# A change to a kernel

A Trainium2 kernel in raw Bass. Each change is traced through the code before it is run; then its result is given, and at the end why.

## The inputs

From the reference program:

~~~python
kernel_name = 'mk_recurrent_d1_jaxref_r8_ce7b84'
~~~

The reference program's inputs, by name, type and shape:

~~~text
L0_attn_x: float32 [8, 512, 128]
L0_attn_A: float32 [64, 64]
L0_attn_dt_A: float32 []
L0_attn_B_w: float32 [64, 128]
L0_attn_B_b: float32 [64]
L0_attn_C_w: float32 [64, 128]
L0_attn_C_b: float32 [64]
L0_attn_D_w: float32 [128, 64]
L0_attn_D_b: float32 [128]
L0_attn_conv_w: float32 [128, 1, 3]
L0_attn_conv_b: float32 [128]
L0_attn_gate_w: float32 [256, 128]
L0_attn_gate_b: float32 [256]
L0_attn_ln_in_g: float32 [128]
L0_attn_ln_in_b: float32 [128]
L0_attn_ln_st_g: float32 [64]
L0_attn_ln_st_b: float32 [64]
L0_ffn_ln_gamma: float32 [128]
L0_ffn_ln_beta: float32 [128]
L0_ffn_abel_w: float32 [128, 128]
L0_ffn_abel_b: float32 [128]
L0_ffn_moe_gate_w: float32 [128, 8]
L0_ffn_moe_gate_b: float32 [8]
L0_ffn_ew1: float32 [8, 128, 256]
L0_ffn_eb1: float32 [8, 256]
L0_ffn_ew2: float32 [8, 256, 128]
L0_ffn_eb2: float32 [8, 128]
L0_ffn_gens: float32 [3, 128, 128]
L0_ffn_gc_w: float32 [256, 1]
L0_ffn_gc_b: float32 [1]
~~~

## The kernel

This version passes the check below. Parts that the changes do not touch are left out, as marked.

~~~python
from contextlib import ExitStack
import concourse.bass as bass
from concourse import mybir
ALU = mybir.AluOpType
ACT = mybir.ActivationFunctionType
AX_X = mybir.AxisListType.X
F32 = mybir.dt.float32
BF16 = mybir.dt.bfloat16
I32 = mybir.dt.int32
P = 128
EPS = 1e-5
SCALE_STEPS = 5
# ... lines 13 to 16 left out
SEG = 16
# ... lines 18 to 20 left out
FIRST_STEP = 12
# ... lines 22 to 32 left out
def build(nc, I, out):
    NB, T, H = I["L0_attn_x"].shape
    S = I["L0_attn_A"].shape[0]
    E, _, F = I["L0_ffn_ew1"].shape
# ... lines 37 to 39 left out
    NS = NB * SUB
    L = T // SEG
# ... lines 42 to 53 left out
    with ExitStack() as ctx:
        sems = {}
        def sem(name):
            if name not in sems:
                sems[name] = ctx.enter_context(nc.semaphore(name))
            return sems[name]
        def sb(name, shape, dt=F32):
            return ctx.enter_context(nc.sbuf_tensor(name, shape, dt))
        banks = [ctx.enter_context(nc.psum_tensor(f"bank{i}", [P, 512], F32)) for i in range(8)]
        ident = sb("ident", [P, P])
        ones = sb("ones", [P, P])
# ... lines 65 to 67 left out
        earlier = sb("earlier", [P, P])
        restart = sb("restart", [P, E, 2, NS])
# ... lines 70 to 73 left out
        rank = sb("rank", [P, NS, E])
# ... lines 75 to 78 left out
        col = {n: cols[:, i:i + 1] for i, n in enumerate(names)}
        conv_w = cols[:, 10:13]
        conv_w1 = cols[:, 13:14]
# ... lines 82 to 96 left out
        xT = sb("xT", [P, NB, T])
        gi = sb("gi", [P, NB, T])
# ... lines 99 to 105 left out
        bias_all3 = sb("bias3", [P, 2, SUB, P], BF16)
        bias3 = bias_all3[0:3]
        D_b3, gate_b3 = (bias3[:, i].rearrange("a s h -> a (s h)") for i in range(2))
        ones_all3 = sb("ones3", [P, P], BF16)
# ... lines 110 to 112 left out
        mgb_all = bcast[:, 2 * P:2 * P + E]
        bias_src = sb("bias_src", [S, 2, P])
        bias_all = sb("bias_all", [P, 3, S])
# ... lines 116 to 118 left out
        B_wT = sb("B_wT", [P, S])
# ... lines 120 to 133 left out
        Mx = sb("Mx", [S, S])
        pick = sb("pick", [S, 2, P])
        Mrep = sb("Mrep", [P, 2, S])
        AbC = sb("AbC", [S, S])
# ... lines 138 to 140 left out
        X = sb("X", [P, NS, P])
# ... lines 142 to 144 left out
        xaT = sb("xaT", [P, NB, T])
        Dv = sb("Dv", [P, L, S])
# ... lines 147 to 178 left out
        N_W = 21
# ... lines 180 to 182 left out
        lg, oh1, oh2, rest = (records[:, i * NS * E:(i + 1) * NS * E].rearrange("p (q e) -> p q e", e=E) for i in range(4))
        hits, places = (records[:, i * NS * E:(i + 2) * NS * E].rearrange("p (e j q) -> p e j q", e=E, j=2) for i in (4, 6))
# ... lines 185 to 198 left out
        row_shift_i = sb("row_shift_i", [P, TILES], I32)
        token_rows_i = sb("token_rows_i", [P, TILES], I32)
# ... lines 201 to 210 stand in the diff
            def load(dst, src, name="weights_loaded"):
                sp.dma_start(dst, src).then_inc(sem(name), 16)
# ... lines 213 to 254 left out
            sp.wait_ge(sem("sort_tables"), 1)
            sp.wait_ge(sem("eb2_stored"), 16)
            sp.dma_start(experts[0:3, :, F + K * W + K:], eb2_parts.rearrange("e a w -> a e w")).then_inc(sem("eb2_stored"), 16)
        def front_gpsimd(pool):
# ... lines 259 to 296 left out
            pool.tensor_copy(row_number, iota_i[:, 0:NS].unsqueeze(2)).then_inc(sem("sort_tables"), 1)
# ... lines 298 to 317 left out
            t.then_inc(sem("bias3_ready"), 1)
            pool.wait_ge(sem("affine"), NB)
            pool.tensor_copy(xpad[:, L + 1, 0:P - 1], xpad[:, 1, 1:P]).then_inc(sem("edges"), 1)
            pool.wait_ge(sem("edges"), 1)
            pool.memset(xpad[:, L + 1, SEG - 1:P:SEG], 0.0).then_inc(sem("edges"), 1)
            pool.tensor_copy(xpad[:, 0, 1:P], xpad[:, L, 0:P - 1]).then_inc(sem("edges"), 1)
# ... lines 324 to 327 left out
            for j in range(2):
                pool.tensor_copy(eb2_part[:, j, 0:W], x).then_inc(sem("eb2_parts"), 1)
                pool.wait_ge(sem("eb2_parts"), 2 * j + 1)
                pool.tensor_tensor(eb2_rest[:, j], x, eb2_part[:, j, 0:W], ALU.subtract).then_inc(sem("eb2_parts"), 1)
                pool.wait_ge(sem("eb2_parts"), 2 * j + 2)
# ... lines 333 to 342 stand in the diff
            def ew2_transposes(q):
                if q == 0:
# ... lines 345 to 348 left out
            def gate_in(i):
                pe.wait_ge(sem("conv"), i + 1)
                if i < 2:
                    pe.wait_ge(sem("ew2T_copied"), i + 1)
# ... lines 353 to 372 stand in the diff
                for k in range(K):
                    t = pe.matmul(banks[1 + e % 2][:, k * W:(k + 1) * W], ew2T[:, e, k, :], Rall[:, :], start=True, stop=True)
                t.then_inc(sem("ew2_rotated"), 1)
            def router(n):
# ... lines 377 to 383 stand in the diff
                t.then_inc(sem("router"), 1)
            pe.wait_ge(sem("expm_loaded"), 48)
# ... lines 386 to 390 left out
            pe.matmul(banks[2][0:S, 0:1], ones[0:1, 0:S], dt_row, start=True, stop=True).then_inc(sem("expm_in"), 1)
            for k in range(TAYLOR - 1, 0, -1):
# ... lines 393 to 405 left out
                if k == 3:
                    pe.wait_ge(sem("weights_loaded"), 16 * N_W)
                    pe.transpose(banks[7][:, 464:464 + E], eb2[:, :], ident[0:E, 0:E])
                    pe.transpose(banks[7][:, 480:480 + E * K], eb1_rows[:, :], ident[0:E * K, 0:E * K])
# ... lines 410 to 422 stand in the diff
                pe.wait_ge(sem("squared_T"), k + 1)
# ... lines 424 to 426 left out
                for m in range(4):
# ... lines 428 to 488 stand in the diff
                part = slice(i * NS // 4, (i + 1) * NS // 4)
# ... lines 490 to 493 left out
            def affine(n):
                act.wait_ge(sem("zT"), n + 1)
# ... lines 496 to 502 stand in the diff
                act.activation(conv_tile(n), xpad[:, n * SUB + 1:(n + 1) * SUB + 1, :], ACT.Identity, bias=col["conv_b"], scale=conv_w1)\
                   .then_inc(sem("conv_centre"), 1)
            def gate(i):
                act.wait_ge(sem("gate_in"), i + 1)
                act.activation(gi[:, conv_order[i], :], banks[3 + i % 2][:, :], ACT.Tanh, scale=0.5, bias=half_gate_b).then_inc(sem("gate_read"), 1)
            def rotated_copy(e):
                act.wait_ge(sem("ew2_rotated"), e + 1)
                act.copy(experts[:, e, F:F + K * W], banks[1 + e % 2][:, 0:K * W]).then_inc(sem("ew2r_ready"), 1)
            act.wait_ge(sem("small_T"), 1)
            act.copy(gate_wT[:, :, :], banks[0][:, 0:2 * P].rearrange("p (j h) -> p j h", j=2))
            act.copy(B_wT[:, :], banks[0][:, 2 * P:2 * P + S]).then_inc(sem("small_copied"), 1)
# ... lines 514 to 517 left out
            act.copy(D_wT[S:P, 1, :], banks[0][S:P, 384:512]).then_inc(sem("small_copied"), 1)
# ... lines 519 to 522 left out
            act.activation(tmp, var, ACT.Sqrt, bias=eps_col[:, :]).then_inc(sem("std_ready"), 1)
            act.wait_ge(sem("var_ready"), 2)
            act.activation(tmp, tmp2, ACT.Sqrt, bias=eps_col[:, :]).then_inc(sem("std_ready"), 1)
# ... lines 526 to 530 left out
            act.copy(eb2T[:, :], banks[7][:, 464:464 + E]).then_inc(sem("rows_copied"), 1)
# ... lines 532 to 537 stand in the diff
                else:
# ... lines 539 to 578 stand in the diff
            steps = {"norm_step": 0, "matrix_step": 0, "routing_step": 0}
            def step(ins, name):
                steps[name] += 1
                ins.then_inc(sem(name), 1)
                dve.wait_ge(sem(name), steps[name])
# ... lines 584 to 589 left out
            def z_tile(n):
                for s in range(SUB):
                    q = n * SUB + s
                    t = dve.tensor_scalar(z_rows[:, q, :], X[:, q, :], rz[:, q:q + 1], nmz[:, q:q + 1], ALU.mult, ALU.add)
                t.then_inc(sem("z_ready"), 1)
            def conv(*tiles):
                for i in tiles:
                    n = conv_order[i]
                    dve.wait_ge(sem("conv_centre"), i + 1)
                    if n == NB - 1:
                        dve.wait_ge(sem("edges"), 2)
                    elif n == 0:
                        dve.wait_ge(sem("edges"), 4)
                    else:
                        dve.wait_ge(sem("affine"), n + 2)
                    o = conv_tile(n)
                    dve.scalar_tensor_tensor(out=o, in0=xpad[:, n * SUB:(n + 1) * SUB, :], scalar=conv_w[:, 0:1], in1=o, op0=ALU.mult, op1=ALU.add)\
                       .then_inc(sem("conv_before"), 1)
                for i in tiles:
                    n = conv_order[i]
                    o = conv_tile(n)
# ... lines 611 to 625 stand in the diff
                    dve.tensor_tensor(mean, st[:, :, 1], st[:, :, 4], ALU.add)
                    dve.tensor_tensor(tmp, st[:, :, 1], st[:, :, 4], ALU.subtract)
                    step(dve.tensor_tensor(var, st[:, :, 2], st[:, :, 5], ALU.add), "norm_step")
# ... lines 629 to 653 left out
            half = 0.5 ** SCALE_STEPS
# ... lines 655 to 658 left out
            dve.tensor_scalar(XT[0:S, 3, 0:S], banks[1][0:S, 384:384 + S], dt_col, half, ALU.mult, ALU.mult).then_inc(sem("expm_arg"), 1)
            dve.wait_ge(sem("expm_arg"), 1)
            dve.scalar_tensor_tensor(out=EX, in0=XE, scalar=1.0 / TAYLOR, in1=ident4, op0=ALU.mult, op1=ALU.add).then_inc(sem("taylor"), 1)
            for k in range(TAYLOR - 1, 0, -1):
# ... lines 663 to 665 left out
                elif k >= 3:
                    norm_statistics(5 - k)
                elif k == 2:
# ... lines 669 to 742 stand in the diff
            step(dve.tensor_reduce(rows_e, totals, AX_X, ALU.add), "routing_step")
            step(dve.tensor_scalar(tiles_e, rows_e, 1.0 / ROWS, 0.498, ALU.mult, ALU.add), "routing_step")
            step(dve.tensor_scalar(tiles_e, tiles_e, 8388608.0, None, ALU.add), "routing_step")
            step(dve.tensor_scalar(tiles_e, tiles_e, -8388608.0, None, ALU.add), "routing_step")
            step(dve.tensor_tensor_scan(ends_e.rearrange("p h e -> p (h e)"), restart_e[:, :, :].rearrange("p h e -> p (h e)"),
                                        tiles_e.rearrange("p h e -> p (h e)"), 0.0, ALU.mult, ALU.add), "routing_step")
            step(dve.tensor_tensor(first_e, ends_e, tiles_e, ALU.subtract), "routing_step")
            step(dve.tensor_scalar(first_e, first_e, float(ROWS), -1.0, ALU.mult, ALU.add), "routing_step")
            step(dve.tensor_tensor(last_e[:, 0], first_e, totals[:, :, :, 0], ALU.add), "routing_step")
            dve.tensor_tensor(last_e[:, 1], first_e, rows_e, ALU.add)
            dve.tensor_tensor(shift_e[:, :, 0, :].rearrange("p e h -> p h e"), first_e, sums[:, :, :, 0], ALU.add)
            step(dve.tensor_tensor(shift_e[:, :, 1, :].rearrange("p e h -> p h e"), last_e[:, 0], sums[:, :, :, 1], ALU.add), "routing_step")
            all_places = places[:, :, :, :].rearrange("p e j (h q) -> p (e j h) q", h=HALVES)
            step(dve.tensor_tensor(all_places, all_places, shift_e[:, :, :, :].rearrange("p e j h -> p (e j h)").unsqueeze(2).broadcast_to([P, 2 * HALVES * E, Q]), ALU.add), "routing_step")
            for j, (one, chosen) in enumerate(((oh1, hits1), (oh2, hits2))):
                dve.tensor_tensor(one, places[:, :, j, :].rearrange("p e q -> p q e"), chosen, ALU.mult).then_inc(sem("own_place"), 1)
            for j, one in enumerate((oh1, oh2)):
                dve.wait_ge(sem("own_place"), j + 1)
# ... lines 761 to 770 stand in the diff
                                   tile_at[:, :, :].unsqueeze(3).broadcast_to([P, HALVES, HALF_TILES, E - 1]), ALU.is_le), "routing_step")
            step(dve.tensor_reduce(expert_f[:, :, :], past, AX_X, ALU.add), "routing_step")
            dve.tensor_copy(expert_of[:, :], expert_f[:, :, :].rearrange("p h t -> p (h t)")).then_inc(sem("tiles_known"), 1)
            for i in range(2):
                step(dve.tensor_tensor(beyond, last_e[:, i].unsqueeze(2).broadcast_to([P, HALVES, HALF_TILES, E]),
                                       slot_at[:, :, :].unsqueeze(3).broadcast_to([P, HALVES, HALF_TILES, E]), ALU.is_lt), "routing_step")
                step(dve.tensor_reduce(row_shift[:, i], beyond, AX_X, ALU.add), "routing_step")
# ... lines 778 to 795 stand in the diff
            cubic(dve, y_now, z_now, y_now, "root", 1, MAGIC_LINEAR, MAGIC_CONST)
# ... lines 797 to 810 left out
        start_now, new_old, kept_old, secant_x, secant_y = (starts[:, i] for i in range(5))
# ... lines 812 to 959 left out
        def vector_round(dve, r):
            def step(turn, count, prev, u, d):
                dve.wait_ge(sem("state"), turn)
                dve.transpose(wT[:, :], prev).then_inc(sem("state_T"), 1)
                exact_root(count, prev, rs[:, u:u + 1])
                dve.wait_ge(sem("product"), turn)
                dve.scalar_tensor_tensor(out=ring[:, u, :], in0=psY, scalar=rs[:, u:u + 1], in1=d, op0=ALU.mult, op1=ALU.add)\
                   .then_inc(sem("state"), 1)
# ... lines 968 to 993 left out
            dve.tensor_tensor(ring[:, 0, :], psY, Dv[:, 0, :], ALU.add).then_inc(sem("state"), 1)
            for k in range(1, UNROLL):
                if k == HALF:
                    dve.wait_ge(sem("stored"), r * (2 * L // HALF) + 4)
                step(at + k + 1, r * L + k, ring[:, k - 1, :], k, Dv[:, k, :])
            with dve.Fori(1, L // UNROLL) as j:
                for u in range(UNROLL):
                    if u % HALF == 0:
                        dve.wait_ge(sem("stored"), r * (2 * L // HALF) + j * 4 + 2 * (u // HALF) + 2)
                    dve.wait_ge(sem("state"), at + j * UNROLL + u + 1)
                    dve.tensor_copy(ends[:, :], Dv[:, ds(j * UNROLL + u, 1), :].squeeze(1)).then_inc(sem("d_copied"), 1)
                    dve.wait_ge(sem("d_copied"), r * (L - UNROLL) + (j - 1) * UNROLL + u + 1)
# ... lines 1006 to 1009 left out
            dve.tensor_scalar(ends[:, :], last, Rho[:, L:L + 1], None, ALU.mult).then_inc(sem("state_T"), 1)
            dve.wait_ge(sem("product"), at + PER)
            dve.wait_ge(sem("stored"), (r + 1) * (2 * L // HALF) + 2)
# ... lines 1013 to 1043 left out
        STEPS = (L - FIRST_STEP) + (ROUNDS - 1) * L
        def round_of(t):
            r, k = divmod(t + FIRST_STEP, L)
# ... lines 1047 to 1069 stand in the diff
            return banks[1 + g % 2][:, 0:F]
        def out_bank(g):
# ... lines 1072 to 1084 left out
        def factor_part(dve, n, part):
# ... lines 1086 to 1090 left out
            elif part == 1:
                dve.wait_ge(sem("factor"), factors_before(n) + 1)
                dve.tensor_reduce(u, products, AX_X, ALU.add).then_inc(sem("factor"), 1)
# ... lines 1094 to 1105 left out
        def value_part(dve, n, i):
            _, _, _, a, rest_g = factors(n)
# ... lines 1108 to 1127 left out
        def summed_part(dve, n, s):
            _, _, _, _, twice_g = factors(n)
# ... lines 1130 to 1172 left out
        def scalar_mix(act, n, t):
            _, u, th, _, _ = factors(n)
# ... lines 1175 to 1232 left out
        def state_affine(act, again, n):
            act.wait_ge(sem("cs_T"), NB * again + n + 1)
            act.activation(csT[:, 2 * n:2 * n + 2, :], bank_in[:, 0:2 * P].rearrange("p (k n) -> p k n", k=2), ACT.Identity,
                           scale=col["ln_st_g"], bias=col["ln_st_b"]).then_inc(sem("state_affine"), 1)
# ... lines 1237 to 1288 left out
        def summed_at(t):
            for n in range(SUMMED, NB):
                if 0 <= t - MIX_AT[n] < SUB:
                    return n, t - MIX_AT[n]
            return None
        def tail_at(t, first):
            n, off = divmod(t - LAST - first, SUB)
            return n if off == 0 and 0 <= n < NB else None
        with nc.Block() as block:
            @block.tensor
            def _(pe):
# ... lines 1300 to 1310 left out
                def abel_transposes(n):
                    pe.wait_ge(sem("abel"), n + 1)
                    pe.wait_ge(sem("gate"), n + 1)
# ... lines 1314 to 1317 left out
                def C_proj(n):
# ... lines 1319 to 1321 left out
                    pe.matmul(bank_side[:, :], C_wT[:, :, :].rearrange("p a n -> p (a n)"), xaT[:, n, :], start=True, stop=True).then_inc(sem("C_proj"), 1)
# ... lines 1323 to 1329 left out
                def layer1(g):
                    w, _, _, _ = record_of(g)
# ... lines 1332 to 1336 left out
                def layer2(g):
                    _, w, _, bias = record_of(g)
# ... lines 1339 to 1344 left out
                    pe.matmul(o, ones_all3[:, :], bias, start=False, stop=True).then_inc(sem("rows_done"), 1)
# ... lines 1346 to 1359 left out
                def keep_warm(times, bank):
                    for _ in range(times):
                        pe.matmul(banks[bank][:, :], ones_all3[:, :], bias_all3[:, 1].rearrange("p s h -> p (s h)"), start=True, stop=True)
                front_tensor(pe)
                pe.wait_ge(sem("eb2_copied"), 1)
                pe.wait_ge(sem("ew2r_ready"), E)
# ... lines 1366 to 1386 stand in the diff
                            rows_transpose(j)
                        if j >= 3:
                            layer2(j - 3)
                    if t in ABEL_AT:
# ... lines 1391 to 1414 left out
            def _(act):
                def C_rows(n):
                    act.wait_ge(sem("C_proj"), n + 1)
                    for a in range(2):
                        half = slice(a * S, (a + 1) * S)
# ... lines 1420 to 1422 left out
                def abel_gelu(n):
# ... lines 1424 to 1426 left out
                    act.activation(abel_now, bank_pre[:, :].rearrange("p (s h) -> p s h", s=SUB), ACT.Gelu, bias=abel_b_col).then_inc(sem("abel"), 1)
                def gate_tanh(n):
                    act.wait_ge(sem("gate_pre"), n + 1)
                    act.activation(gi[:, n, :], bank_side[:, :], ACT.Tanh, scale=0.5).then_inc(sem("gate"), 1)
                def abel_copies(n):
# ... lines 1432 to 1437 left out
                    act.activation(dot_h[:, q + 3:q + 4], bank_side[:, P:W], ACT.Identity, scale=0.5, bias=half_gc_b).then_inc(sem("abel_rows"), 1)
                def rows_transposed(g):
# ... lines 1440 to 1442 left out
                    act.activation(rows_T[:, g % 2, :], bank_in[:, 0:P], ACT.Identity, scale=col["ln_gamma"], bias=col["ln_beta"]).then_inc(sem("rows_T"), 1)
                def gelus(g):
                    _, _, bias, _ = record_of(g)
# ... lines 1446 to 1458 left out
                act.activation(neg_half[:, :], ident[:, :], ACT.Identity, scale=-0.5).then_inc(sem("neg_half"), 1)
                for t in range(STEPS + 12):
# ... lines 1461 to 1481 left out
                    n = tail_at(t, 6)
                    if n is not None:
                        state_affine(act, 0, n)
                fallback(act, None, scalar_redo)
# ... lines 1486 to 1491 stand in the diff
                    if n is not None:
                        scaled_by_C(dve, 0, n)
                    n = tail_at(t, 11)
                    if n is not None:
# ... lines 1496 to 1522 left out
            def _(pool):
# ... lines 1524 to 1564 left out
            def _(sp):
# ... lines 1566 to 1592 left out
                sp.wait_ge(sem("ew2r_ready"), E)
# ... lines 1594 to 1619 left out
def kernel(**inputs):
# ... lines 1621 to 1625 left out
    arrays, I = {}, {}
    for name in _INS:
# ... lines 1628 to 1631 left out
        I[name] = nc.dram_tensor(f"in_{name}", a.shape, _mybir.dt.from_np(a.dtype), kind="ExternalInput").ap()
# ... lines 1633 to 1636 left out
~~~

## The check

Each version is built for the chip and then run in the instruction-level simulator with its race detector on. The run must end, and the outputs must be finite and agree with the reference within bounds. A version can fail by a data race, a semaphore race, a deadlock, NaN or inf, wrong values, a read of memory that it has not written, or a refusal by the build. The simulator fills memory that was never written with NaN and refuses most reads of bytes that still belong to an earlier tile. The race detector takes semaphore waits and drains, with what follows from them, as order. Queue order serves between TensorE's matmuls and transposes, except in the row-tile case below; on another engine it does not order a compute instruction's write after an earlier compute instruction's read, whatever the distance. It also counts as data races, when nothing orders them, two engines on one PSUM bank and 32-partition quadrant, reads included; two matmuls from different row tiles of one tiling mode into one bank and quadrant; and two Pool instructions in which different Q7 cores both read or both write the same 16 partitions, the cores being counted from each operand's start partition. A wait on an engine's compute instruction covers its earlier compute instructions. Most reads of SBUF or PSUM bytes last written under another tensor's name are refused, padding included.

## Change 1, to the kernel above

~~~diff
--- before.py
+++ after.py
@@ -201,10 +201,28 @@
         top = sb("top", [P, 6, NS])
         m1, m2, r_1, r_2, tw, margin = (top[:, i, :] for i in range(6))
         w1, w2 = weights[:, :, 0], weights[:, :, 1]
-        conv_order = list(range(1, NB)) + [0]
-        group_order = [1, 2, 3, 0]
+        conv_order = list(range(1, NB - 1)) + [0, NB - 1]
+        group_order = [1, 2, 0, 3]
         def per_expert(ap):
             return ap.unsqueeze(2).broadcast_to([P, NS, E])
+        def B_bank(i):
+            return (banks[5], banks[3], banks[5], banks[4])[i]
+        def B_half(pe, i, half):
+            g = group_order[i]
+            for k in range(4 * half, 4 * half + 4):
+                x = gi[:, 2 * g + k // 4, (k % 4) * P:(k % 4 + 1) * P]
+                t = pe.matmul(B_bank(i)[:, k * S:(k + 1) * S], x, B_wT[:, :], start=True, stop=True)
+            if half:
+                t.then_inc(sem("B_proj"), 1)
+        def gated(dve, i):
+            n = conv_order[i]
+            dve.wait_ge(sem("gate_read"), i + 1)
+            dve.scalar_tensor_tensor(out=gi[:, n, :], in0=gi[:, n, :], scalar=1.0, in1=xaT[:, n, :], op0=ALU.add, op1=ALU.mult).then_inc(sem("gated"), 1)
+        def B_copy(dve, i):
+            g = group_order[i]
+            dve.wait_ge(sem("B_proj"), i + 1)
+            dve.tensor_tensor(Dv[:, g * 8:g * 8 + 8, :], B_bank(i)[:, :].rearrange("p (k n) -> p k n", n=S),
+                              bias_all[:, 2, :].unsqueeze(1).broadcast_to([P, 8, S]), ALU.add).then_inc(sem("B_copied"), 1)
         def conv_tile(n):
             return xaT[:, n, :].rearrange("p (k n) -> p k n", k=SUB)
         def front_sync(sp):
@@ -333,10 +351,16 @@
                 x = eb2_rest[:, j]
             pool.tensor_copy(eb2_part[:, 2, 0:W], x).then_inc(sem("eb2_parts"), 1)
         def front_tensor(pe):
+            def own_rows(n):
+                if n % 2:
+                    pe.wait_ge(sem("odd_rows"), n // 2 + 1)
+                else:
+                    pe.wait_ge(sem("even_rows"), n // 2 + 1)
             def z_transposes(n):
                 pe.wait_ge(sem("z_ready"), n + 1)
                 if n >= 2:
-                    pe.wait_ge(sem("zT_used"), n - 1)
+                    pe.wait_ge(sem("affine"), n - 1)
+                    own_rows(n - 2)
                 for s in range(SUB):
                     t = pe.transpose(banks[7 * (n % 2)][:, s * P:(s + 1) * P], z_rows[:, n * SUB + s, :], ident[:, :])
                 t.then_inc(sem("zT"), 1)
@@ -353,20 +377,19 @@
                 else:
                     pe.wait_ge(sem("gate_read"), i - 1)
                 pe.matmul(banks[3 + i % 2][:, :], gate_wT[:, 1, :], xaT[:, conv_order[i], :], start=True, stop=True).then_inc(sem("gate_in"), 1)
-            def tokens_product(bank, src, w, i, name):
-                g = group_order[i]
-                for k in range(8):
-                    x = src[:, 2 * g + k // 4, (k % 4) * P:(k % 4 + 1) * P]
-                    t = pe.matmul(banks[bank][:, k * S:(k + 1) * S], x, w, start=True, stop=True)
-                t.then_inc(sem(name), 1)
             def B_product(i):
-                pe.wait_ge(sem("gated"), min(2 * i + 3, NB))
-                if i >= 2:
-                    pe.wait_ge(sem("B_copied"), i - 1)
-                elif i == 0:
+                if i == 0:
+                    pe.wait_ge(sem("gated"), 3)
                     pe.wait_ge(sem("ew2T_copied"), 3)
                     pe.wait_ge(sem("B_centred"), 1)
-                tokens_product(5 * (1 - i % 2), gi, B_wT[:, :], i, "B_proj")
+                else:
+                    pe.wait_ge(sem("gated"), 5)
+                    pe.wait_ge(sem("gate_read"), NB - 1)
+                B_half(pe, i, 0)
+                B_half(pe, i, 1)
+            def keep_clock(times):
+                for _ in range(times):
+                    pe.matmul(banks[2][:, :], ones_all3[:, :], bias_all3[:, 1].rearrange("p s h -> p (s h)"), start=True, stop=True)
             def ew2_rotation(e):
                 if e >= 2:
                     pe.wait_ge(sem("ew2r_ready"), e - 1)
@@ -377,7 +400,7 @@
                 if n == 0:
                     pe.wait_ge(sem("small_loaded"), 32)
                     pe.wait_ge(sem("ew2T_copied"), 4)
-                pe.wait_ge(sem("zT_used"), n + 1)
+                own_rows(n)
                 for q in range(n * SUB, (n + 1) * SUB):
                     x = xT[:, n, (q % SUB) * P:(q % SUB + 1) * P]
                     t = pe.matmul(banks[6][:, q * E:(q + 1) * E], x, router_w[:, :], start=True, stop=True)
@@ -410,13 +433,15 @@
                     pe.matmul(banks[7][:, 0:2 * P], ones[0:1, :], gc_w_row, start=True, stop=True)
                     pe.matmul(banks[7][:, 2 * P:2 * P + E], ones[0:1, :], mgb_row, start=True, stop=True)
                     pe.matmul(banks[7][:, 2 * P + E:2 * P + E + 1], ones[0:1, :], gc_b_row, start=True, stop=True).then_inc(sem("rows_all"), 1)
+                if k == 1:
+                    pe.wait_ge(sem("small_copied"), 2)
+                    z_transposes(0)
             pe.wait_ge(sem("taylor"), TAYLOR)
             for m in range(4):
                 t = pe.transpose(banks[2][:, m * P:(m + 1) * P], EX[:, m, :], ident[:, :])
             t.then_inc(sem("exp_T"), 1)
-            pe.wait_ge(sem("small_copied"), 2)
-            z_transposes(0)
             pe.wait_ge(sem("rows_copied"), 1)
+            z_transposes(1)
             for k in range(SCALE_STEPS):
                 if k:
                     pe.wait_ge(sem("squared"), k)
@@ -428,61 +453,51 @@
                     t = pe.matmul(banks[2][:, m * P:(m + 1) * P], EX[:, m, :], ET[:, m, :], start=True, stop=True)
                 t.then_inc(sem("square_T"), 1)
                 if k < 3:
-                    z_transposes(2 * k + 1)
                     z_transposes(2 * k + 2)
+                    z_transposes(2 * k + 3)
+                if k == 0:
+                    router(0)
+                elif k < 3:
+                    router(2 * k - 1)
+                    router(2 * k)
                 elif k == 3:
-                    z_transposes(7)
-                else:
-                    gate_in(0)
-                if k == 1:
-                    router(0)
-                elif k >= 2:
-                    router(2 * k - 3)
-                    router(2 * k - 2)
+                    router(5)
+                    router(6)
+                    router(7)
             pe.wait_ge(sem("squared"), SCALE_STEPS)
             pe.wait_ge(sem("squared_T"), SCALE_STEPS + 1)
             pe.matmul(banks[1][:, 0:P], ET[:, 1, :], EX[:, 2, :], start=True, stop=True).then_inc(sem("rot"), 1)
-            gate_in(1)
-            router(NB - 1)
             pe.wait_ge(sem("rot_copied"), 1)
             pe.matmul(banks[1][:, P:2 * P], ET[:, 0, :], R23[:, :], start=True, stop=True).then_inc(sem("rot"), 1)
-            gate_in(2)
             pe.wait_ge(sem("scan_matrix"), 2)
-            pe.wait_ge(sem("zT_used"), NB)
+            pe.wait_ge(sem("affine"), NB)
             for i, m in enumerate((center, AbC)):
                 pe.matmul(banks[7][:, i * S:(i + 1) * S], bias_src[:, i, :], m[:, :], start=True, stop=True)
             for c in range(2):
                 t = pe.matmul(banks[7][:, 2 * S + c * S:2 * S + (c + 1) * S], pick[:, c, :], Mx[:, :], start=True, stop=True)
             t.then_inc(sem("scan_bias"), 1)
-            gate_in(3)
-            pe.wait_ge(sem("rot_copied"), 2)
             pe.wait_ge(sem("rot_copied"), 3)
             ew2_rotation(0)
             ew2_rotation(1)
-            gate_in(4)
-            ew2_rotation(2)
-            ew2_rotation(3)
-            gate_in(5)
-            ew2_rotation(4)
-            ew2_rotation(5)
-            gate_in(6)
-            ew2_rotation(6)
-            ew2_rotation(7)
             pe.wait_ge(sem("scan_biases"), 1)
             pe.matmul(banks[7][0:E, 256:256 + W], eb2T[:, :], Rall[:, :], start=True, stop=True).then_inc(sem("eb2_rotated"), 1)
-            gate_in(7)
-            B_product(0)
+            for e in range(2, E):
+                ew2_rotation(e)
+            pe.wait_ge(sem("ew2r_ready"), E)
+            pe.wait_ge(sem("bias3_ready"), 1)
+            keep_clock(6)
             pe.wait_ge(sem("counted"), 1)
             pe.wait_ge(sem("logits_read"), 1)
             pe.matmul(banks[6][:, 256:256 + 2 * HALVES * E], earlier[:, :], places[:, :, :, Q - 1:NS:Q], start=True, stop=True)
             pe.matmul(banks[6][:, 288:288 + 2 * HALVES * E], ones[:, :], places[:, :, :, Q - 1:NS:Q], start=True, stop=True).then_inc(sem("count_sums"), 1)
+            for i in range(NB):
+                gate_in(i)
+                keep_clock(2)
+            B_product(0)
             B_product(1)
-            B_product(2)
-            pe.wait_ge(sem("B_copied"), 1)
-            for k in range(8, 16):
-                t = pe.matmul(banks[1][:, 0:S], ones[:, :], Dv[:, k, :], start=(k == 8), stop=(k == 15))
-            t.then_inc(sem("drive_sum"), 1)
-            B_product(3)
+            keep_clock(4)
+            pe.wait_ge(sem("mean_drive"), 1)
+            pe.matmul(banks[1][:, 0:S], ones[:, :], new_old, start=True, stop=True).then_inc(sem("drive_sum"), 1)
         def front_scalar(act):
             xr = I["L0_attn_x"].rearrange("b (q k) h -> (b q) k h", k=L)
             for i in range(4):
@@ -496,7 +511,8 @@
                 z = banks[7 * (n % 2)][:, :]
                 act.activation(xpad[:, n * SUB + 1:(n + 1) * SUB + 1, :], z.rearrange("p (k n) -> p k n", k=SUB), ACT.Identity,
                                bias=col["ln_in_b"], scale=col["ln_in_g"]).then_inc(sem("affine"), 1)
-                act.activation(xT[:, n, :], z, ACT.Identity, bias=col["ln_beta"], scale=col["ln_gamma"]).then_inc(sem("zT_used"), 1)
+                if n % 2 == 0:
+                    act.activation(xT[:, n, :], z, ACT.Identity, bias=col["ln_beta"], scale=col["ln_gamma"]).then_inc(sem("even_rows"), 1)
             def conv_centre(i):
                 n = conv_order[i]
                 act.wait_ge(sem("affine"), n + 1)
@@ -532,6 +548,8 @@
             act.wait_ge(sem("rows_copied_a"), 1)
             act.mul(half_gc_b, bcast[:, 2 * P + E:2 * P + E + 1], 0.5)
             act.mul(half_gate_b, col["gate_b_in"], 0.5).then_inc(sem("half_biases"), 1)
+            act.wait_ge(sem("weights_loaded"), 16 * N_W)
+            affine(0)
             for k in range(SCALE_STEPS + 1):
                 if k == 0:
                     act.wait_ge(sem("exp_T"), 1)
@@ -539,40 +557,27 @@
                     act.wait_ge(sem("square_T"), k)
                 act.copy(ET[:, :, :], banks[2][:, :].rearrange("p (m n) -> p m n", m=4)).then_inc(sem("squared_T"), 1)
                 if k == 0:
-                    affine(0)
-                    act.wait_ge(sem("half_columns"), 1)
+                    affine(1)
                 elif k <= 3:
-                    affine(2 * k - 1)
                     affine(2 * k)
+                    affine(2 * k + 1)
                 elif k == 4:
-                    affine(7)
+                    act.wait_ge(sem("z_ready"), NB)
                     for i in range(3):
                         conv_centre(i)
-            for i in range(3, 6):
+            for i in range(3, NB):
                 conv_centre(i)
             act.wait_ge(sem("half_biases"), 1)
             act.activation(junk_col[:, :], eps_col[:, :], ACT.Gelu)
-            act.wait_ge(sem("bias3_ready"), 1)
-            gate(0)
-            conv_centre(6)
-            conv_centre(7)
-            gate(1)
-            gate(2)
-            gate(3)
             rotated_copy(0)
             rotated_copy(1)
-            gate(4)
-            rotated_copy(2)
-            rotated_copy(3)
-            gate(5)
-            rotated_copy(4)
-            rotated_copy(5)
-            gate(6)
-            rotated_copy(6)
-            rotated_copy(7)
             act.wait_ge(sem("eb2_rotated"), 1)
             act.copy(eb2r[:, :], banks[7][0:E, 256:256 + W]).then_inc(sem("eb2_copied"), 1)
-            gate(7)
+            for e in range(2, E):
+                rotated_copy(e)
+            act.wait_ge(sem("bias3_ready"), 1)
+            for i in range(NB):
+                gate(i)
             act.wait_ge(sem("margin"), 1)
             act.activation(tw, margin, ACT.Tanh, scale=0.5).then_inc(sem("margin_tanh"), 1)
         def front_vector(dve):
@@ -611,15 +616,9 @@
                     dve.wait_ge(sem("conv_before"), i + 1)
                     dve.scalar_tensor_tensor(out=o, in0=xpad[:, n * SUB + 2:(n + 1) * SUB + 2, :], scalar=conv_w[:, 2:3], in1=o, op0=ALU.mult, op1=ALU.add)\
                        .then_inc(sem("conv"), 1)
-            def gated(i):
-                n = conv_order[i]
-                dve.wait_ge(sem("gate_read"), i + 1)
-                dve.scalar_tensor_tensor(out=gi[:, n, :], in0=gi[:, n, :], scalar=1.0, in1=xaT[:, n, :], op0=ALU.add, op1=ALU.mult).then_inc(sem("gated"), 1)
-            def B_copy(i):
-                g = group_order[i]
-                dve.wait_ge(sem("B_proj"), i + 1)
-                dve.tensor_tensor(Dv[:, g * 8:g * 8 + 8, :], banks[5 * (1 - i % 2)][:, :].rearrange("p (k n) -> p k n", n=S),
-                                  bias_all[:, 2, :].unsqueeze(1).broadcast_to([P, 8, S]), ALU.add).then_inc(sem("B_copied"), 1)
+            def odd_rows(n):
+                dve.wait_ge(sem("affine"), n + 1)
+                dve.tensor_scalar(xT[:, n, :], banks[7][:, :], col["ln_gamma"], col["ln_beta"], ALU.mult, ALU.add).then_inc(sem("odd_rows"), 1)
             def norm_statistics(part):
                 if part == 0:
                     dve.wait_ge(sem("stats"), NB)
@@ -669,74 +668,68 @@
                     z_tile(0)
                 else:
                     z_tile(1)
+                    z_tile(2)
                 dve.wait_ge(sem("taylor_product"), TAYLOR - k)
                 dve.scalar_tensor_tensor(out=EX, in0=banks[1][:, :].rearrange("p (m n) -> p m n", m=4), scalar=1.0 / k, in1=ident4,
                                          op0=ALU.mult, op1=ALU.add).then_inc(sem("taylor"), 1)
             dve.wait_ge(sem("weights_loaded"), 16 * N_W)
-            dve.tensor_scalar(conv_w1, conv_w[:, 1:2], 1.0, None, ALU.add).then_inc(sem("half_columns"), 1)
+            dve.tensor_scalar(conv_w1, conv_w[:, 1:2], 1.0, None, ALU.add)
             dve.tensor_scalar(bias_src[:, 0, :], ones[0:S, :], col["B_b"][0:S], None, ALU.mult)
             dve.tensor_scalar(bias_src[:, 1, :], ones[0:S, :], col["ln_st_b"][0:S], None, ALU.mult)
+            def chosen_rank(logits, m, r, onehot, chosen):
+                step(dve.tensor_tensor(onehot, logits, per_expert(m), ALU.is_equal), "routing_step")
+                step(dve.tensor_tensor(onehot, onehot, rank[:, :, :], ALU.mult), "routing_step")
+                step(dve.tensor_reduce(r, onehot, AX_X, ALU.max), "routing_step")
+                step(dve.tensor_tensor(chosen, rank[:, :, :], per_expert(r), ALU.is_equal), "routing_step")
+            def largest(logits, m, r, onehot, chosen):
+                step(dve.tensor_reduce(m, logits, AX_X, ALU.max), "routing_step")
+                chosen_rank(logits, m, r, onehot, chosen)
+            hits1, hits2 = (hits[:, :, j, :].rearrange("p e q -> p q e") for j in range(2))
             for k in range(SCALE_STEPS):
-                if k < 3:
+                if k == 0:
+                    z_tile(3)
+                    odd_rows(1)
+                elif k < 3:
                     z_tile(2 * k + 2)
-                    if k < 2:
-                        z_tile(2 * k + 3)
+                    z_tile(2 * k + 3)
+                    odd_rows(2 * k + 1)
                 elif k == 3:
-                    z_tile(7)
+                    odd_rows(7)
                 else:
-                    conv(0)
+                    dve.wait_ge(sem("router"), NB)
+                    dve.wait_ge(sem("sort_tables"), 1)
+                    dve.tensor_tensor(lg, banks[6][:, 0:NS * E].rearrange("p (s e) -> p s e", s=NS),
+                                      mgb_all.unsqueeze(1).broadcast_to([P, NS, E]), ALU.add).then_inc(sem("logits_read"), 1)
+                    dve.wait_ge(sem("logits_read"), 1)
+                    largest(lg, m1, r_1, oh1, hits1)
                 dve.wait_ge(sem("square_T"), k + 1)
                 dve.tensor_copy(EX, banks[1][:, :].rearrange("p (m n) -> p m n", m=4)).then_inc(sem("squared"), 1)
             dve.wait_ge(sem("squared"), SCALE_STEPS)
             step(dve.tensor_reduce(row_mean[0:S], EX[0:S, 3, 0:S], AX_X, ALU.add), "matrix_step")
             step(dve.tensor_scalar(row_mean[0:S], row_mean[0:S], 1.0 / S, None, ALU.mult), "matrix_step")
             dve.tensor_scalar(AbC[:, :], EX[0:S, 3, 0:S], row_mean[0:S], None, ALU.subtract).then_inc(sem("scan_matrix"), 1)
+            dve.wait_ge(sem("scan_matrix"), 1)
+            dve.tensor_scalar(Mx[:, :], AbC[:, :], col["ln_st_g"][0:S], None, ALU.mult).then_inc(sem("scan_matrix"), 1)
             dve.wait_ge(sem("rot"), 1)
             dve.tensor_copy(R23[:, :], banks[1][:, 0:P]).then_inc(sem("rot_copied"), 1)
-            dve.wait_ge(sem("scan_matrix"), 1)
-            dve.tensor_scalar(Mx[:, :], AbC[:, :], col["ln_st_g"][0:S], None, ALU.mult).then_inc(sem("scan_matrix"), 1)
-            conv(1, 2)
+            step(dve.scalar_tensor_tensor(out=rest, in0=hits1, scalar=-3e38, in1=lg, op0=ALU.mult, op1=ALU.add), "routing_step")
+            step(dve.tensor_reduce(m2, rest, AX_X, ALU.max), "routing_step")
             dve.wait_ge(sem("rot"), 2)
             dve.tensor_copy(Rall[:, 0:P], banks[1][:, P:2 * P]).then_inc(sem("rot_copied"), 1)
             dve.wait_ge(sem("rot_copied"), 2)
             dve.tensor_tensor_reduce(R23[:, :], Rall[:, 0:P], gc_w_all[:, P:2 * P], 1.0, 0.0, ALU.mult, ALU.add, rot_gc).then_inc(sem("rot_copied"), 1)
+            chosen_rank(rest, m2, r_2, oh2, hits2)
+            dve.tensor_tensor(margin, m1, m2, ALU.subtract).then_inc(sem("margin"), 1)
+            dve.wait_ge(sem("scan_bias"), 1)
+            dve.tensor_copy(Mrep[:, :, :], banks[7][:, 2 * S:4 * S].rearrange("p (c n) -> p c n", c=2))
+            dve.tensor_copy(bias_all[:, 0:2, :], banks[7][:, 0:2 * S].rearrange("p (c n) -> p c n", c=2)).then_inc(sem("scan_biases"), 1)
+            dve.tensor_tensor_scan(places[:, :, :, :].rearrange("p e j q -> p (e j q)"), restart[:, :, :, :].rearrange("p e j q -> p (e j q)"),
+                                   hits[:, :, :, :].rearrange("p e j q -> p (e j q)"), 0.0, ALU.mult, ALU.add).then_inc(sem("counted"), 1)
             dve.wait_ge(sem("small_copied"), 1)
             step(dve.tensor_reduce(row_mean_b, B_wT[:, :], AX_X, ALU.add), "matrix_step")
             step(dve.tensor_scalar(row_mean_b, row_mean_b, 1.0 / S, None, ALU.mult), "matrix_step")
             dve.tensor_scalar(B_wT[:, :], B_wT[:, :], row_mean_b, 0.5, ALU.subtract, ALU.mult).then_inc(sem("B_centred"), 1)
-            gated(0)
-            conv(3, 4)
-            dve.wait_ge(sem("scan_bias"), 1)
-            dve.tensor_copy(Mrep[:, :, :], banks[7][:, 2 * S:4 * S].rearrange("p (c n) -> p c n", c=2))
-            dve.tensor_copy(bias_all[:, 0:2, :], banks[7][:, 0:2 * S].rearrange("p (c n) -> p c n", c=2)).then_inc(sem("scan_biases"), 1)
-            gated(1)
-            conv(5)
-            dve.wait_ge(sem("scan_biases"), 1)
-            dve.tensor_tensor(bias_all[:, 2, :], bias_all[:, 0, :], bias_all[:, 1, :], ALU.add).then_inc(sem("scan_biases"), 1)
-            gated(2)
-            conv(6, 7)
-            def largest(logits, m, r, onehot, chosen):
-                step(dve.tensor_reduce(m, logits, AX_X, ALU.max), "routing_step")
-                step(dve.tensor_tensor(onehot, logits, per_expert(m), ALU.is_equal), "routing_step")
-                step(dve.tensor_tensor(onehot, onehot, rank[:, :, :], ALU.mult), "routing_step")
-                step(dve.tensor_reduce(r, onehot, AX_X, ALU.max), "routing_step")
-                step(dve.tensor_tensor(chosen, rank[:, :, :], per_expert(r), ALU.is_equal), "routing_step")
-            hits1, hits2 = (hits[:, :, j, :].rearrange("p e q -> p q e") for j in range(2))
-            dve.wait_ge(sem("router"), NB)
-            dve.wait_ge(sem("sort_tables"), 1)
-            dve.tensor_tensor(lg, banks[6][:, 0:NS * E].rearrange("p (s e) -> p s e", s=NS),
-                              mgb_all.unsqueeze(1).broadcast_to([P, NS, E]), ALU.add).then_inc(sem("logits_read"), 1)
-            dve.wait_ge(sem("logits_read"), 1)
-            largest(lg, m1, r_1, oh1, hits1)
-            gated(3)
-            step(dve.scalar_tensor_tensor(out=rest, in0=hits1, scalar=-3e38, in1=lg, op0=ALU.mult, op1=ALU.add), "routing_step")
-            largest(rest, m2, r_2, oh2, hits2)
-            dve.tensor_tensor(margin, m1, m2, ALU.subtract).then_inc(sem("margin"), 1)
-            dve.wait_ge(sem("sort_tables"), 1)
-            dve.tensor_tensor_scan(places[:, :, :, :].rearrange("p e j q -> p (e j q)"), restart[:, :, :, :].rearrange("p e j q -> p (e j q)"),
-                                   hits[:, :, :, :].rearrange("p e j q -> p (e j q)"), 0.0, ALU.mult, ALU.add).then_inc(sem("counted"), 1)
-            gated(4)
-            gated(5)
+            conv(0)
             dve.wait_ge(sem("count_sums"), 1)
             sums = banks[6][:, 256:256 + 2 * HALVES * E].rearrange("p (e j h) -> p h e j", h=HALVES, j=2)
             totals = banks[6][:, 288:288 + 2 * HALVES * E].rearrange("p (e j h) -> p h e j", h=HALVES, j=2)
@@ -761,10 +754,18 @@
                 dve.tensor_reduce(slots_f[:, j], one, AX_X, ALU.add).then_inc(sem("own_slot"), 1)
             dve.wait_ge(sem("own_slot"), 2)
             dve.tensor_copy(slots[:, :, :], slots_f[:, :, :]).then_inc(sem("slots_ready"), 1)
-            for i in range(6, NB):
-                gated(i)
-            B_copy(0)
-            B_copy(1)
+            gated(dve, 0)
+            conv(1, 2)
+            dve.wait_ge(sem("scan_biases"), 1)
+            dve.tensor_tensor(bias_all[:, 2, :], bias_all[:, 0, :], bias_all[:, 1, :], ALU.add).then_inc(sem("scan_biases"), 1)
+            gated(dve, 1)
+            conv(3)
+            gated(dve, 2)
+            conv(4)
+            gated(dve, 3)
+            conv(5)
+            gated(dve, 4)
+            conv(6, 7)
             dve.wait_ge(sem("scan_biases"), 2)
             dve.tensor_scalar(bias_all[:, 1, :], bias_all[:, 1, :], first_col[:, :], None, ALU.mult).then_inc(sem("scan_biases"), 1)
             step(dve.tensor_tensor(past, ends_e[:, :, 0:E - 1].unsqueeze(2).broadcast_to([P, HALVES, HALF_TILES, E - 1]),
@@ -778,18 +779,35 @@
                 step(dve.tensor_tensor(row_shift[:, i], row_shift[:, i], expert_f[:, :, :], ALU.subtract), "routing_step")
             step(dve.tensor_tensor(row_shift[:, 1], row_shift[:, 1], slot_at[:, :, :], ALU.mult), "routing_step")
             dve.tensor_tensor(row_shift_i[:, :].rearrange("p (h t) -> p h t", h=HALVES), row_shift[:, 0], row_shift[:, 1], ALU.add).then_inc(sem("tiles_known"), 1)
-            B_copy(2)
-            B_copy(3)
+            B_copy(dve, 0)
+            dve.wait_ge(sem("B_copied"), 1)
+            dve.tensor_reduce(new_old, Dv[:, 8:16, :].rearrange("p k n -> p n k"), AX_X, ALU.add).then_inc(sem("mean_drive"), 1)
+            gated(dve, 5)
+            gated(dve, 6)
             dve.wait_ge(sem("margin_tanh"), 1)
             dve.tensor_scalar(w1, tw, 0.25, 0.25, ALU.mult, ALU.add)
             dve.tensor_scalar(w2, tw, -0.25, 0.25, ALU.mult, ALU.add).then_inc(sem("weights_ready"), 1)
-            dve.wait_ge(sem("B_copied"), 4)
-            dve.wait_ge(sem("scan_biases"), 3)
-            dve.tensor_tensor(Dv[:, 0, :], Dv[:, 0, :], bias_all[:, 1, :], ALU.subtract)
+            B_copy(dve, 1)
+        def late_front(dve, t):
+            if t == 0:
+                gated(dve, 7)
+            elif t == 4:
+                dve.wait_ge(sem("B_copied"), 2)
+                B_copy(dve, 2)
+            elif t == 5:
+                dve.wait_ge(sem("B_copied"), 3)
+                dve.wait_ge(sem("scan_biases"), 3)
+                dve.tensor_tensor(Dv[:, 0, :], Dv[:, 0, :], bias_all[:, 1, :], ALU.subtract).then_inc(sem("scan_biases"), 1)
+            elif t == 10:
+                B_copy(dve, 3)
+            elif t == 12:
+                dve.wait_ge(sem("B_copied"), 4)
+            elif t == L - FIRST_STEP:
+                dve.wait_ge(sem("scan_biases"), 4)
         def first_start(dve):
             dve.wait_ge(sem("drive_sum"), 1)
             dve.tensor_scalar(kept_old, banks[1][:, 0:S], 1.0 / (8 * P), None, ALU.mult).then_inc(sem("mean_drive"), 1)
-            dve.wait_ge(sem("mean_drive"), 1)
+            dve.wait_ge(sem("mean_drive"), 2)
             square(dve, q_now, kept_old).then_inc(sem("norm"), 1)
             dve.wait_ge(sem("norm"), 1)
             first_guess(dve, 1)
@@ -1047,23 +1065,23 @@
             return r, k, t + 1 + r
         LAST = STEPS - L
         SLOTS = TILES + 3
-        FIRST_SLOT = 20
+        FIRST_SLOT = 11
         SLOT_AT = {}
         for t in range(FIRST_SLOT, STEPS):
             if (t - FIRST_SLOT) % 6 != 5 and len(SLOT_AT) < SLOTS:
                 SLOT_AT[t] = len(SLOT_AT)
         assert len(SLOT_AT) == SLOTS
         LAST_SLOT = max(SLOT_AT)
-        ABEL_AT = {0: 0, 4: 1, 8: 2, 12: 3, 16: 4, 25: 5, 43: 6, 61: 7}
-        GATE_AT = {1: 0, 5: 1, 9: 2, 13: 3, 17: 4, 31: 5, 49: 6, 67: 7}
-        ROWS_AT = {3: 0, 7: 1, 11: 2, 15: 3, 19: 4, 37: 5, 55: 6, 73: 7}
-        C_AT = {79: 0, 85: 1, 91: 2, 97: 3, 103: 4, 109: 5, 115: 6, 121: 7}
-        SCATTER_LEAD = 12
-        SCATTERS_AT = {t: (2, 1, 2, 1, 2)[t % 5] for t in range(20)}
-        SCATTERS_AT.update({t: 1 for t in range(20, 25)})
-        SCATTERS_AT.update({t: 1 for t in range(25, 55) if t % 2 == 0})
+        ABEL_AT = {0: 0, 6: 1, 10: 2, 22: 3, 40: 4, 58: 5, 76: 6, 94: 7}
+        GATE_AT = {3: 0, 7: 1, 12: 2, 28: 3, 46: 4, 64: 5, 82: 6, 100: 7}
+        ROWS_AT = {5: 0, 9: 1, 16: 2, 34: 3, 52: 4, 70: 5, 88: 6, 106: 7}
+        C_AT = {108: 0, 109: 1, 110: 2, 111: 3, 112: 4, 113: 5, 114: 6, 116: 7}
+        B_AT = {1: (2, 0), 2: (2, 1), 4: (3, 0), 8: (3, 1)}
+        SCATTER_LEAD = 24
+        SCATTERS_AT = {t: (1, 2, 1, 1, 2)[t % 5] for t in range(15)}
+        SCATTERS_AT.update({t: 1 for t in range(15, 47) if t % 5 in (1, 3, 4)})
         assert SCATTER_LEAD + sum(SCATTERS_AT.values()) == 4 * Q
-        MIX_AT = [79, 86, 93, 100, 122, 127, 132, 137]
+        MIX_AT = [70, 77, 84, 91, 117, 122, 127, 133]
         VALUES_PER_STEP = 2
         SUMMED = NB // HALVES
         def hidden_bank(g):
@@ -1366,21 +1384,26 @@
                 pe.wait_ge(sem("bias3_ready"), 1)
                 pe.wait_ge(sem("sort_tables"), 1)
                 pe.wait_ge(sem("weights_loaded"), 16 * N_W)
-                keep_warm(12, 2)
                 for t in range(STEPS):
                     r, k, turn = round_of(t)
                     if r == ROUNDS - 2 and k == 0:
                         pe.wait_ge(sem("state_T"), turn)
                         pe.matmul(psK, shift[:, :], start_now, start=True, stop=True)
                     tensor_step(pe, turn)
-                    if t < FIRST_SLOT and t not in ABEL_AT and t not in GATE_AT and t not in ROWS_AT:
-                        keep_warm(2, 2)
-                    elif t > LAST_SLOT and t not in C_AT and tail_at(t, 6) is None and tail_at(t, 9) is None and summed_at(t) is None:
+                    if t > LAST_SLOT and t not in C_AT and tail_at(t, 6) is None and tail_at(t, 9) is None and summed_at(t) is None:
                         if t >= MIX_AT[NB - 1]:
                             pe.wait_ge(sem("ffn"), SUMMED + 1)
                         keep_warm(4, 4 if MIX_AT[SUMMED] <= t < MIX_AT[NB - 1] else 1)
+                    if t in B_AT:
+                        i, half = B_AT[t]
+                        pe.wait_ge(sem("gated"), NB - 1 if i == 2 else NB)
+                        pe.wait_ge(sem("B_copied"), 1)
+                        pe.wait_ge(sem("gate_read"), NB)
+                        B_half(pe, i, half)
                     if t in SLOT_AT:
                         j = SLOT_AT[t]
+                        if j == 0:
+                            pe.wait_ge(sem("B_copied"), 4)
                         if 2 <= j < TILES + 2:
                             layer1(j - 2)
                         if j < TILES:
@@ -1486,6 +1509,7 @@
             @block.vector
             def _(dve):
                 def while_waiting(t):
+                    late_front(dve, t)
                     for n in range(NB):
                         vector_mix(dve, n, t)
                     n = tail_at(t, 8)
~~~

### Trace

1. Hunks in order.
   - `conv_order` becomes [1,2,3,4,5,6,0,7] and `group_order` [1,2,0,3]. `B_bank` (banks 5,3,5,4), `B_half`, `gated` and `B_copy` become shared helpers.
   - PE front: `own_rows` (`odd_rows`/`even_rows`) replaces `zT_used`. `B_product`'s body and `keep_clock` (bank 2) are new.
   - PE order: z transposes and routers move earlier, gates move after the count. The drive sum takes `new_old` into bank 1.
   - ACT: xT is written for even n only, `affine(0)` moves earlier, the `half_columns` wait goes, gates come last.
   - DVE: `odd_rows` reads bank 7. Routing moves into squaring step 4. B copies and `Dv[:,0]` are partly deferred to `late_front`. `mean_drive` now reaches 2.
   - Schedules: slots from 11, new ABEL/GATE/ROWS/C/MIX/SCATTER tables, `B_AT` in the PE main loop, and `late_front` in `while_waiting`.

2. Do the gated counts match the groups? Group 1 is tiles 2,3, at indices 1,2: count 3. Group 2 is tiles 4,5, indices 3,4: count 5. Group 0 is tiles 0,1, indices 6 and 0: count 7 = NB-1. Group 3 is tiles 6,7, indices 5 and 7: count 8. `B_product` waits 3 and 5, `B_AT` waits NB-1 and NB. All match.

3. Conv waits with the new order: i=6 is n=0 and waits `edges` 4; i=7 is n=7 and waits `edges` 2, which follows Pool's wait on `affine` NB. Tiles 1 to 6 wait `affine` n+2, covering the next tile's first row. Closed.

4. B banks. Bank 5 for i=0 waits `ew2T_copied` 3, as the earlier code did for that bank. Bank 3 for i=1 follows `gate_in(6)`; `gate_read >= 7` says ACT has read it. Bank 5 for i=2 waits `B_copied` 1. Bank 4 for i=3 waits `gate_read` 8, which covers gate 7. Each matmul has start and stop set and its own 64 columns, so cleared has_written bits between halves lose no sum.

5. z transposes. Even n uses bank 0, odd n bank 7. Reuse by n waits `affine` n-1 and `own_rows(n-2)`: n=3 waits `odd_rows` 1, n=4 waits `even_rows` 2, n=7 waits `odd_rows` 3. Could ACT and DVE collide on bank 7? DVE waits `affine` n+1, raised by ACT's only read of bank 7 for odd n. The next PE write waits for DVE. Closed.

6. Deadlock in the squaring loop. PE's `z_transposes(0)` at Taylor k=1 needs `z_ready` 1, given by DVE at k=2 before that iteration's product wait. PE k=0 needs `z_ready` 4 and `odd_rows` 1. DVE gives both before its `square_T` 1 wait; `odd_rows(1)` needs `affine(1)`, whose transpose PE issued before the loop. At k=1, `odd_rows(3)` needs zT 4, from PE k=0. At k=2, z 7 needs `odd_rows(5)`, which needs zT 6, from k=1. At k=3, `router(7)` needs `odd_rows(7)`, needing `affine` 8, from zT 8 at k=2; ACT reaches it after `square_T` 3. DVE k=4 waits `router` 8, all issued by k=3. No cycle. The `ew2T_copied` 4 increments are in omitted lines; the ACT and DVE loops are printed whole from here and hold none, so they come earlier.

7. The removed `half_columns` wait: who orders `conv_w1` for ACT? `act.wait_ge(sem("z_ready"), NB)` precedes `conv_centre(0)`. DVE's `z_tile(7)` at k=2 comes after the `conv_w1` write, and a wait on an instruction covers earlier ones. Closed.

8. Bank 7 afterwards. The scan-bias matmuls wait `scan_matrix` 2 and `affine` 8. DVE's `scan_matrix` increment follows `odd_rows(7)`, so that read is done. `eb2_rotated` waits `scan_biases` 1, after DVE's two reads of bank 7.

9. Banks 1, 2, 6. `ew2_rotation(0)` waits `rot_copied` 3. `keep_clock` writes bank 2 after `ew2r_ready` E, so ACT's reads are done, and reads `bias_all3` after `bias3_ready`. Count sums write into bank 6 after `logits_read` and `counted`. The last rotations on bank 1 were read before the drive sum.

10. Routing. `rest` waits on `hits1` through `step`; `m2` is reduced with a step, then `chosen_rank` does the rest of the old `largest`. The scan runs after both `hits` steps. The dropped second `sort_tables` wait stands earlier in DVE's stream.

11. Late-front order across PE, DVE and ACT. PE waits `counted`, issues the sums, then eight `gate_in`. DVE does `conv(0)`, takes the sums, then gates and convs in rising order; `gated(4)` precedes `conv(6,7)`, and `gate_in(5)` needs only `conv` 6 and `gate_read` 4. ACT gates after the rotated copies, which PE finished. `B_product(0)` needs `gated` 3, `B_product(1)` `gated` 5; both come before `B_copy(dve,0)`. No cycle.

12. Mean. `new_old` is reduced over `Dv[:,8:16]`, which is `B_copy` 0 with g=1, after `B_copied` 1. PE waits `mean_drive` 1; DVE's second increment follows `drive_sum`, and `first_start` waits 2. The scale stays 1/(8*P). `bias_all[:,2]` is written before, with the `scan_biases` 2 wait before `B_copy`.

13. Dv in the recurrence. The printed B order gives 8 steps per group and four groups, L=32. t=0..3 use k=12..15 (group 1). t=4 uses k=16 and waits `B_copied` 2. t=12 uses k=24 and waits 4. t=20 uses k=0 and waits `scan_biases` 4, raised at t=5 after `B_copied` 3. `late_front` is the first thing in `while_waiting`. Its call site is in omitted lines; its name places it before the product is used.

14. Main-loop cycles. Is `B_proj` 3 available at DVE t=4? PE issues it at t=2, waiting on `gated` 7, `B_copied` 1 and `gate_read` 8, all from the front. `B_proj` 4 is issued at t=8 after `gated(7)` at t=0; DVE uses it at t=10. PE's slot 0 at t=11 waits `B_copied` 4, given at t=10. Closed.

15. `gate_tanh(n)` overwrites `gi[:,n]`. Tile 0 is at t=3, after B group 0 at t=1,2: ACT waits `gate_pre`, a later PE matmul, covering the B reads. Tile 1 is at t=7; tiles 6,7 are at 82 and 100, after t=8. Closed.

16. Do ABEL/GATE/ROWS at t<11 share banks 3, 4 or 5 with the B halves? `bank_pre`, `bank_side`, `bank_in` are defined in omitted lines. The printed wait before slot 0 guards the slot banks; the rest cannot be settled.

17. Scatters: 24 + 3*7 = 45; t=15..46 gives 6*3+1 = 19; total 64. The old table gives 12+32+5+15 = 64, so the assert holds. 32 scatters are issued by t=5, six steps before slot 0; the old gap was eight (t=12 to 20). The gather lines are omitted, so some risk stays. The C table at 108 to 116 precedes `scaled_by_C`, which uses tail offset 8. MIX stays eight steps behind the first half's slots.

18. Weighing: every printed wait has its producer and every printed bank reuse is guarded. The riskiest new accesses are DVE's bank 7 read, closed by `own_rows` and `scan_matrix`, and the B halves in the main loop, closed by `B_copied`, `gate_read` and the slot-0 wait. Residual doubt lies in the omitted bank names and gather timing. The forecast is a pass.

Verdict before the run: it passes the check (chance of passing: 77 in 100).

### Result

The version passed the check. It also gave the right result on a Trainium2 chip.

## Why change 1 passed

A near version failed with a data race:

~~~text
PsumBankConflict: PSUM bank conflict (core 0): Activation READ(bank7) and the earlier DVE READ(bank7) both use PSUM bank 7, partitions 0-31, and nothing orders them: the earlier instruction is DVE instruction #86 and engine Activation is only synchronized with DVE instructions through #78.
[cut]
~~~

From that version to this one:

~~~diff
--- before.py
+++ after.py
@@ -618,5 +618,5 @@
                        .then_inc(sem("conv"), 1)
             def odd_rows(n):
-                dve.wait_ge(sem("zT"), n + 1)
+                dve.wait_ge(sem("affine"), n + 1)
                 dve.tensor_scalar(xT[:, n, :], banks[7][:, :], col["ln_gamma"], col["ln_beta"], ALU.mult, ALU.add).then_inc(sem("odd_rows"), 1)
             def norm_statistics(part):
~~~

It could most easily have broken in bank 7. For odd n both ACT's `affine(n)` and DVE's new `odd_rows(n)` read `banks[7]`, and two engines on one bank and quadrant collide even when both only read. The rule stands in the check's text and in the PSUM page of the Trainium skill.

`dve.wait_ge(sem("affine"), n + 1)` keeps the reads apart. That increment sits on ACT's `xpad` activation, and `if n % 2 == 0:` makes it ACT's only read of bank 7 for odd n, so DVE starts after it. On the far side, PE refills bank 7 only after `own_rows(n - 2)`, so ACT's next read, behind `zT`, also follows DVE's.

The near version waited on `zT` instead. That signals only that PE has filled the bank, and `act.wait_ge(sem("zT"), n + 1)` releases ACT at the same point. Its message reports an `Activation READ(bank7)` and DVE instruction #86 reading bank 7, with ACT synchronized with DVE only through #78. Likely these are `affine(n)` and `odd_rows(n)` for one odd n; the message does not name the source lines. The one changed wait supplies the missing order. The chip run of this version gave the right result; the near version on a chip is not run.

The trace in hindsight. Step 5 decided it: it asked whether ACT and DVE could collide on bank 7 and closed that with the `affine` wait. Step 18 names the same access but credits `own_rows` and `scan_matrix`, which guard only the reuse after DVE's read. Step 17's "MIX stays eight steps behind the first half's slots" cannot be recounted, since the slot count rests on left-out lines; its scatter sums (45, 19, 64) are right. Steps 6, 13, 16 and 17 lean on left-out lines: the `ew2T_copied` increments, the call site of `while_waiting`, the bank names and the gathers. The pass shows no failure from these in the simulator, and the chip's result was right.

To carry over. When a second engine takes over one of two reads of a PSUM bank, make its wait name the other engine's read and not only the producer's write, and make the refill wait for both readers.
